# A change to a kernel

A Trainium2 kernel in raw Bass. Each change is traced through the code before it is run; then its result is given, and at the end why.

## The inputs

From the reference program:

~~~python
kernel_name = 'mk_hybrid_d1_jaxref_r8_3efc69'
~~~

The reference program's inputs, by name, type and shape:

~~~text
L0_attn_a_x: float32 [16, 256, 128]
L0_attn_a_Wq: float32 [128, 128]
L0_attn_a_bq: float32 [128]
L0_attn_a_Wk: float32 [128, 128]
L0_attn_a_bk: float32 [128]
L0_attn_a_Wv: float32 [128, 128]
L0_attn_a_bv: float32 [128]
L0_attn_a_Wo: float32 [128, 128]
L0_attn_a_bo: float32 [128]
L0_attn_a_nrope_freq: float32 [1]
L0_attn_b_attn_w: float32 [384, 128]
L0_attn_b_attn_b: float32 [384]
L0_attn_b_out_w: float32 [128, 128]
L0_attn_b_out_b: float32 [128]
L0_ffn_w1_w: float32 [512, 128]
L0_ffn_w1_s: float32 [512]
L0_ffn_w2_w: float32 [512, 128]
L0_ffn_w2_s: float32 [512]
L0_ffn_h1_w: float32 [512, 512]
L0_ffn_h1_s: float32 [512]
L0_ffn_h2_w: float32 [512, 512]
L0_ffn_h2_s: float32 [512]
L0_ffn_w3_w: float32 [128, 512]
L0_ffn_w3_s: float32 [128]
~~~

## The kernel

This version passes the check below. Parts that the changes do not touch are left out, as marked.

~~~python
from contextlib import ExitStack
import concourse.bass as bass
import numpy as np
from concourse import mybir
F32 = mybir.dt.float32
F32R = mybir.dt.float32r
BF16 = mybir.dt.bfloat16
I32 = mybir.dt.int32
ALU = mybir.AluOpType
ACT = mybir.ActivationFunctionType
AX = mybir.AxisListType
P = 128
# ... lines 13 to 15 left out
TILES = TOK // P
# ... lines 17 to 33 left out
COLS = {}
for _name, _n in (("s1", KC), ("s2", KC), ("h1s", KC), ("h2s", KC), ("b_content", 1), ("b_spatial", 1), ("b_swapped", 1),
                  ("bq_b", 1), ("bk_b", 1), ("freq", 1), ("exponent", 1), ("sign", 1), ("factor", 1), ("w3s", 1)):
    COLS[_name] = (sum(n for _, n in COLS.values()), _n)
N_COLS = sum(n for _, n in COLS.values())
# ... lines 39 to 43 left out
    def after(self, n):
        return Block(self.pair + (self.odd + n) // 2, (self.odd + n) % 2)
# ... lines 46 to 50 left out
def is_block(b, t):
    return isinstance(b.t, int) and b.t == t
def build(nc, io):
    ctx = ExitStack()
    with ctx:
# ... lines 56 to 60 left out
        banks5 = ctx.enter_context(nc.psum_tensor("banks5", [P, 5, 512], F32))
        banks = [banks5[:, i, :] for i in range(5)]
        banks3 = ctx.enter_context(nc.psum_tensor("banks3", [P, 3, 512], F32))
        X = sb("X", [P, B * T // P, E])
        ident = sb("ident", [P, P])
# ... lines 66 to 78 left out
        def col(name, i=0):
            at, _ = COLS[name]
# ... lines 81 to 97 left out
        def pool_constants(pool):
# ... lines 99 to 101 left out
            nc.gpsimd.memset(ident[:, :], 0.0).then_inc(s_const, 1)
            pool.wait_ge(s_const, 4)
            nc.gpsimd.affine_select(out=ident[:, :], in_=ident[:, :], compare_op=ALU.not_equal, fill=1.0,
                                    base=0, pattern=[[-1, P]], channel_multiplier=1).then_inc(s_const, 1)
        CONSTANTS = 5
        class Norm:
# ... lines 108 to 115 left out
            def dve(self, dve, b, first):
                self.dve_stats(dve, b)
                self.dve_apply(dve, b, first)
# ... lines 119 to 125 left out
            def dve_apply(self, dve, b, first):
                t = b.t
                dve.wait_ge(self.rstd, t + 1)
                if not first:
# ... lines 130 to 152 left out
            def pe(self, pe, b, bank):
                pe.wait_ge(self.xn, TILES * (b.t + 1))
                for s in range(TILES):
                    last = nc.tensor.transpose(bank[:, s * P:(s + 1) * P], xn[:, s, :], ident[:, :])
# ... lines 157 to 159 left out
        def mm(out, lhsT, rhs, start=True, stop=True):
            return nc.tensor.matmul(out, lhsT, rhs, start=start, stop=stop)
        def project(bank, w, xT):
            return mm(bank[:, :], w, xT)
        def token_major(bank, xT, w):
            for s in range(TILES):
                last = mm(bank[:, s * P:(s + 1) * P], xT[:, s * P:(s + 1) * P], w)
# ... lines 167 to 169 left out
        def wait(engine, semaphore, value):
            if not isinstance(value, int) or value > 0:
                engine.wait_ge(semaphore, value)
        LAST = BLOCKS - 1
        FIRST_BLOCK, SECOND_BLOCK = Block(0, 0), Block(0, 1)
# ... lines 175 to 195 left out
        def pool_b_constants(pool):
            nc.gpsimd.memset(constant_rows[:, :, :], 0.0).then_inc(s_cr, 1)
            nc.gpsimd.memset(ident_b[:, :], 0.0).then_inc(s_cp, 1)
            nc.gpsimd.memset(mask[:, :, :], 0.0).then_inc(s_cp, 1)
            pool.wait_ge(s_cr, 1)
            nc.gpsimd.memset(constant_rows[0:1, 1, :], 1.0).then_inc(s_cr, 1)
            pool.wait_ge(s_cp, 2)
            nc.gpsimd.affine_select(out=ident_b[:, :], in_=ident_b[:, :], compare_op=ALU.not_equal, fill=1.0,
                                    base=0, pattern=[[-1, P]], channel_multiplier=1).then_inc(s_cp, 1)
            nc.gpsimd.affine_select(out=mask[:, 0:3:2, :], in_=mask[:, 0:3:2, :], compare_op=ALU.is_ge, fill=MASKED,
                                    base=0, pattern=[[0, 2], [-1, P]], channel_multiplier=1).then_inc(s_cp, 1)
# ... lines 207 to 213 left out
        def attention_a(link):
# ... lines 215 to 238 left out
            o_bank = banks3[:, 2, :]
# ... lines 240 to 249 left out
            s_v = sem("a_v_product")
            s_st = sem("a_rope_straight")
            s_tu = sem("a_rope_turned")
# ... lines 253 to 257 left out
            s_vr = sem("a_v_ready")
# ... lines 259 to 263 left out
            s_pc = [sem(f"a_probabilities_copied{h}") for h in range(HA)]
            s_pv = sem("a_values_weighted")
            s_oc = sem("a_outputs_copied")
            s_y = sem("a_projected")
            s_bo = sem("a_bias_added_to_x")
            s_half = sem("a_x_updated_by_first_head")
            s_done = sem("a_x_updated")
            def sp_program(sp):
                sp.dma_start(wA[:, :, :], io["wA"].rearrange("p (w e) -> p w e", e=E)).then_inc(s_w, 16)
                sp.dma_start(X[:, TILES:2 * TILES, :], x_dram[:, TILES:2 * TILES, :]).then_inc(s_x1, 16)
                sp.dma_start(rows[:, :, :], io["rows"].rearrange("p (r e) -> p r e", e=E)).then_inc(s_in, 16)
                for n in (FIRST_BLOCK, SECOND_BLOCK):
                    ffn["sp_piece"](sp, n, True)
                sp.dma_start(X[:, 2 * TILES:, :], x_dram[:, 2 * TILES:, :]).then_inc(s_x2, 16)
                blocks = [Block(i // 2, i % 2) for i in range(BLOCKS)]
                for n in blocks:
                    sp_moves(sp, n)
                    if n.t >= 1:
                        for piece in blocks[2:4] if n.t == 1 else blocks[n.t + 2:n.t + 3]:
                            ffn["sp_piece"](sp, piece, False)
# ... lines 284 to 289 stand in the diff
                sp.wait_ge(s_co, t + 1)
                for i, to in enumerate((qT, kT)):
                    sp.dma_start(to[n.odd][0:P:2, :], content[HALF_P * i:HALF_P * (i + 1), :]).then_inc(s_mc, 16)
                sp.wait_ge(s_ro, t + 1)
                for i, to in enumerate((qT, kT)):
                    sp.dma_start(to[n.odd][1:P:2, :], spatial[HALF_P * i:HALF_P * (i + 1), :]).then_inc(s_ms, 16)
            def pool_tables(pool):
                nc.gpsimd.iota(posi[:, :], pattern=[[1, T]], base=0, channel_multiplier=0).then_inc(s_tab, 1)
                pool.wait_ge(s_cols, 16)
                pool.wait_ge(s_tabd, 3)
                nc.gpsimd.tensor_tensor(tcol[:, 3:4], tcol[:, 2:3], col("exponent"), ALU.pow).then_inc(s_tab, 1)
            def act_tables(act):
                act.wait_ge(s_cols, 16)
                nc.scalar.activation(tcol[:, 0:1], col("freq"), ACT.Exp, scale=-1.0).then_inc(s_taba, 1)
                act.wait_ge(s_tabd, 6)
                nc.scalar.activation(tab[1][:, :], tab[0][:, :], ACT.Sin).then_inc(s_taba, 1)
                nc.scalar.activation(tab[2][:, :], tab[3][:, :], ACT.Sin).then_inc(s_taba, 1)
            def dve_tables(dve):
                dve.wait_ge(s_cols, 16)
                nc.vector.tensor_tensor(b_content[:, :], col("b_content"), col("factor"), ALU.mult).then_inc(s_bc, 1)
# ... lines 310 to 314 left out
                nc.vector.tensor_scalar(tcol[:, 2:3], tcol[:, 4:5], SDT_L, MIN_L * BASE_FREQUENCY,
                                        ALU.mult, ALU.add).then_inc(s_tabd, 1)
            def dve_angles(dve):
                dve.wait_ge(s_tab, 2)
                nc.vector.tensor_copy(tab[1][:, :], posi[:, :]).then_inc(s_tabd, 1)
                dve.wait_ge(s_tabd, 4)
                nc.vector.tensor_scalar(tab[2][:, :], tab[1][:, :], tcol[:, 3:4], float(ANGLE_STEP / 2),
                                        ALU.mult, ALU.mult).then_inc(s_tabd, 1)
                dve.wait_ge(s_tabd, 5)
                nc.vector.tensor_scalar_min(tab[0][:, :], tab[2][:, :], BELOW_PI)
                nc.vector.tensor_scalar(tab[3][:, :], tab[2][:, :], -1.0, float(np.pi / 2),
                                        ALU.mult, ALU.add).then_inc(s_tabd, 1)
            def dve_products(dve):
                dve.wait_ge(s_taba, 3)
                dve.wait_ge(s_cols, 16)
                nc.vector.tensor_tensor(tab[0][:, :], tab[1][:, :], tab[2][:, :], ALU.mult).then_inc(s_tabd, 1)
                nc.vector.tensor_tensor(tab[3][:, :], tab[1][:, :], tab[1][:, :], ALU.mult).then_inc(s_tabd, 1)
                dve.wait_ge(s_tabd, 8)
                nc.vector.tensor_scalar(S[:, :], tab[0][:, :], col("sign"), 2.0, ALU.mult, ALU.mult).then_inc(s_tr, 1)
                nc.vector.tensor_scalar(tab[1][:, :], tab[3][:, :], col("factor"), -2.0,
# ... lines 335 to 342 stand in the diff
                project(misc, wA[:, W_SWAPPED, :], xnT[n.odd][:, :]).then_inc(s_wr, 1)
            def pe_content(pe, n):
                wait(pe, s_co, n.t)
                project(content_bank, wA[:, W_CONTENT, :], xnT[n.odd][:, :]).then_inc(s_wc, 1)
# ... lines 347 to 354 stand in the diff
                    pe.wait_ge(s_mc, 16 * MOVES * (b.t + 1))
                    pe.wait_ge(s_ms, 16 * MOVES * (b.t + 1))
                wait(pe, s_ex, UNITS * b.t + HA * s)
                for qt in range(2):
                    for h in range(HA):
                        at = slice(DA * h, DA * (h + 1))
                        last = mm(score[:, h, qt * T:(qt + 1) * T],
                                  qT[b.odd][at, s * T + qt * P:s * T + (qt + 1) * P],
                                  kT[b.odd][at, s * T:(s + 1) * T])
                last.then_inc(s_sc, 1)
            def pe_probT(pe, b, s, h):
                pe.wait_ge(s_ex, UNITS * b.t + HA * s + h + 1)
                wait(pe, s_pc[h], SEQS * b.t + s)
                for kc in range(2):
                    for qt in range(2):
                        last = nc.tensor.transpose(pT_bank[h][:, kc * T + qt * P:kc * T + (qt + 1) * P],
                                                   prob[s][:, h, qt, kc * P:(kc + 1) * P], ident[:, :])
                last.then_inc(s_pt[h], 1)
            def pe_pv(pe, b, s):
                for h in range(HA):
                    pe.wait_ge(s_pc[h], SEQS * b.t + s + 1)
                if s == 0:
                    wait(pe, s_oc, b.t)
                    pe.wait_ge(s_vr, b.t + 1)
                for kc in range(2):
                    for h in range(HA):
                        at = slice(DA * h, DA * (h + 1))
                        last = mm(o_bank[at, s * T:(s + 1) * T], v[b.odd][:, 2 * s + kc, at], probT[h][:, kc, :],
                                  start=kc == 0, stop=kc == 1)
                last.then_inc(s_pv, 1)
            def pe_out(pe, b, bank0=content_bank, bank1=spatial_bank):
                pe.wait_ge(s_oc, b.t + 1)
                for s in range(TILES):
                    for h, bank in enumerate((bank0, bank1)):
                        at = slice(DA * h, DA * (h + 1))
                        last = mm(bank[:, s * P:(s + 1) * P], oT[at, s * P:(s + 1) * P], wA[at, WO, :])
                last.then_inc(s_y, 1)
            def pe_body(pe, b, before, one, two):
                n1, n2 = b.after(1), b.after(2)
                nxt = link["next"]
# ... lines 395 to 400 stand in the diff
                if before:
                    pe.wait_ge(s_co, b.t + 2)
                    pe.wait_ge(s_st, b.t + 2)
                    if two:
                        pe_out(pe, b.after(-1))
                    else:
                        pe.wait_ge(s_vr, BLOCKS)
                        pe_out(pe, b.after(-1), content_bank, misc)
                if one:
                    pe_scores(pe, n1, 0)
                if two:
                    pe_T(pe, n2)
                else:
                    nxt["pe_T"](pe, FIRST_BLOCK)
                for h in range(HA):
                    pe_probT(pe, b, 1, h)
                if two:
                    pe_swapped(pe, n2)
                    if before:
                        pe.wait_ge(s_half, b.t)
                    pe_content(pe, n2)
                    if before:
                        pe.wait_ge(s_done, b.t)
                    pe_spatial(pe, n2)
                else:
                    pe.wait_ge(s_done, b.t)
                    ffn["pe_total"](pe)
# ... lines 428 to 445 stand in the diff
            def pe_last(pe, parts):
                nxt = link["next"]
                pe_scores(pe, LAST_BLOCK, 1)
                for h in range(HA):
                    pe_probT(pe, LAST_BLOCK, 0, h)
                nxt["pe_gate"](pe, FIRST_BLOCK, 0, parts)
                pe_pv(pe, LAST_BLOCK, 0)
                pe_out(pe, LAST_BLOCK.after(-1), pT_bank[0], pT_bank[1])
                pe.wait_ge(s_ex, UNITS * BLOCKS)
                nxt["pe_gate"](pe, FIRST_BLOCK, 1, parts)
                pe.wait_ge(s_done, BLOCKS - 1)
                for h in range(HA):
                    pe_probT(pe, LAST_BLOCK, 1, h)
                nxt["pe_gate"](pe, FIRST_BLOCK, 2, parts)
                pe_pv(pe, LAST_BLOCK, 1)
                nxt["pe_T"](pe, SECOND_BLOCK)
                nxt["pe_gate"](pe, FIRST_BLOCK, 3, parts)
            def pe_tail(pe, at, c):
                if (at, c) == ("first", 0):
                    pe.wait_ge(link["next"]["split_written"], 2)
                    pe_out(pe, LAST_BLOCK, o_bank, spatial_bank)
# ... lines 467 to 469 left out
            def act_content(act, n):
                act.wait_ge(s_wc, n.t + 1)
                wait(act, s_mc, 16 * MOVES * n.t)
                nc.scalar.activation(content[:, :], content_bank[:, :], ACT.Identity, bias=b_content[:, :],
                                     scale=col("factor")).then_inc(s_co, 1)
            def act_exp(act, b, s):
                act.wait_ge(s_nm, SEQS * b.t + s + 1)
                wait(act, s_in_, b.t - 1)
                for h in range(HA):
                    wait(act, s_pt[h], SEQS * (b.t - 1) + s + 1)
# ... lines 480 to 484 left out
            def act_probT(act, b, s, h):
                act.wait_ge(s_pt[h], SEQS * b.t + s + 1)
                wait(act, s_pv, SEQS * b.t + s)
                nc.scalar.activation(probT[h][:, :, :], pT_bank[h][:, :].rearrange("p (k q) -> p k q", k=2),
                                     ACT.Copy).then_inc(s_pc[h], 1)
            def act_out(act, b):
                act.wait_ge(s_pv, SEQS * (b.t + 1))
                wait(act, s_y, b.t)
                nc.scalar.activation(oT[:, :], o_bank[:, :], ACT.Copy).then_inc(s_oc, 1)
            def act_body(act, b, before, one, two):
                n1, n2 = b.after(1), b.after(2)
# ... lines 496 to 498 left out
                if two and not is_block(b, 0):
                    ffn["beside"]["act"](act, n2)
                for h in range(HA):
                    act_probT(act, b, 0, h)
                act_exp(act, b, 1)
                if two:
                    norm.act_apply(act, n2)
                    act_xT(act, n2)
                for h in range(HA):
                    act_probT(act, b, 1, h)
                if not two:
                    nxt["act_xhi"](act, FIRST_BLOCK)
                if one:
                    act_exp(act, n1, 0)
                if two:
                    act_content(act, n2)
                if is_block(b, 0):
                    ffn["beside"]["act"](act, n2)
            def act_program(act):
                act_xT(act, FIRST_BLOCK)
                nc.scalar.preload_act_table(ACT.Exp)
# ... lines 520 to 529 stand in the diff
                act_out(act, LAST_BLOCK.after(-1))
                for h in range(HA):
                    act_probT(act, LAST_BLOCK, 0, h)
                nxt["act_tanh"](act, FIRST_BLOCK, 0)
                act_exp(act, LAST_BLOCK, 1)
                nxt["act_tanh"](act, FIRST_BLOCK, 1)
                for h in range(HA):
                    act_probT(act, LAST_BLOCK, 1, h)
                nxt["act_tanh"](act, FIRST_BLOCK, 2)
                act_out(act, LAST_BLOCK)
                nxt["act_xhi"](act, SECOND_BLOCK)
                nxt["act_tanh"](act, FIRST_BLOCK, 3)
            def as_seqs(ap):
                return ap.rearrange("p (s t) -> p s t", s=SEQS)
            def dve_swapped(dve, n):
                dve.wait_ge(s_wr, n.t + 1)
                wait(dve, s_ro, n.t)
                nc.vector.scalar_tensor_tensor(
                    out=as_seqs(turned[:, :]), in0=as_seqs(misc[:, :]), scalar=col("b_swapped"),
                    in1=S[:, :].unsqueeze(1).to_broadcast([P, SEQS, T]), op0=ALU.add, op1=ALU.mult).then_inc(s_tu, 1)
            def dve_spatial(dve, n):
                dve.wait_ge(s_ws, n.t + 1)
                wait(dve, s_ro, n.t)
                nc.vector.scalar_tensor_tensor(
                    out=as_seqs(straight[:, :]), in0=as_seqs(spatial_bank[:, :]), scalar=col("b_spatial"),
                    in1=C[:, :].unsqueeze(1).to_broadcast([P, SEQS, T]), op0=ALU.add, op1=ALU.mult).then_inc(s_st, 1)
            def dve_v(dve, n):
                dve.wait_ge(s_v, n.t + 1)
                nc.vector.tensor_tensor(v[n.odd][:, :, :], tiles_of(misc), row4("bv"), ALU.add).then_inc(s_vr, 1)
            def dve_max(dve, b, s):
                dve.wait_ge(s_sc, SEQS * b.t + s + 1)
                wait(dve, s_ex, UNITS * (b.t - 1) + HA * (s + 1))
                nc.vector.reduce_max(nm[s][:, :, :], score[:, :, :].rearrange("p h (q k) -> p h q k", q=2),
                                     AX.X, negate=True).then_inc(s_nm, 1)
# ... lines 564 to 570 left out
                for s in range(TILES):
                    x = X[:, bass.ds(TILES * b.t + s, 1), :]
                    last = nc.vector.scalar_tensor_tensor(
                        out=x, in0=tiles_of(bank)[:, s:s + 1, :], scalar=inv[b.odd][:, s // 2, h, s % 2:s % 2 + 1],
                        in1=x, op0=ALU.mult, op1=ALU.add)
                last.then_inc(s_done if h else s_half, 1)
            def dve_body(dve, b, before, one, two):
                n1, n2 = b.after(1), b.after(2)
                nxt = link["next"]
                if two:
                    norm.dve_stats(dve, n2)
                else:
                    ffn["beside"]["dve"](dve, n1)
                    ffn["dve_total"](dve)
                    nxt["norm"].dve_stats(dve, FIRST_BLOCK)
                dve_max(dve, b, 1)
                if one:
                    dve_v(dve, n1)
                if not two:
                    norm.dve_free(dve)
# ... lines 591 to 632 stand in the diff
                nxt = link["next"]
                dve_max(dve, LAST_BLOCK, 1)
                nxt["norm"].dve_stats(dve, b1)
                dve_inverse(dve, LAST_BLOCK.after(-1))
                nxt["dve_gate"](dve, b0, 0)
                for h in range(HA):
                    dve_update(dve, LAST_BLOCK.after(-1), h, pT_bank[h])
                nxt["dve_gate"](dve, b0, 1)
                nxt["dve_gate"](dve, b0, 2)
                nxt["norm"].dve_apply(dve, b1, False)
                nxt["dve_gate"](dve, b0, 3)
                nxt["dve_xlo"](dve, b1)
            def dve_tail(dve, c):
                if c == 0:
                    dve_inverse(dve, LAST_BLOCK)
                    dve_update(dve, LAST_BLOCK, 0, o_bank)
                    dve_update(dve, LAST_BLOCK, 1, spatial_bank)
            def pool_rope(pool, n):
                pool.wait_ge(s_st, n.t + 1)
                pool.wait_ge(s_tu, n.t + 1)
                wait(pool, s_ms, 16 * MOVES * n.t)
                nc.gpsimd.tensor_tensor(spatial[:, :], straight[:, :], turned[:, :], ALU.add).then_inc(s_ro, 1)
            def pool_body(pool, b, before, one, two):
                if two:
                    norm.pool(pool, b.after(2), True)
                    norm.pool_shift(pool, b.after(2))
# ... lines 659 to 669 stand in the diff
                    ffn["beside"]["pool"](pool, b.after(2))
# ... lines 671 to 680 stand in the diff
                nxt = link["next"]
                pool.wait_ge(s_nm, SEQS * BLOCKS)
                nc.gpsimd.tensor_tensor(xblk(LAST), xblk(LAST), row4("bo"), ALU.add).then_inc(s_bo, 1)
                nxt["norm"].pool(pool, b1)
                for c in range(KC):
                    nxt["pool_hlo"](pool, b0, c)
            return Stage(done=s_done, sp=sp_program, act_tables=act_tables, act=act_program, dve_tables=dve_tables,
                         dve=dve_program, dve_tail=dve_tail, pool_tables=pool_tables, pool=pool_program, pe=pe_program,
                         pe_last=pe_last, pe_tail=pe_tail, act_tail=lambda act, c: None, pool_tail=lambda pool, c: None)
        ffn = {}
        GENERAL = ((0, 0), (0, 1), (1, 0))
        WHOLE = ((0, 0), (0, 1))
        def ffn_weights():
            whi = sb("whi", [P, WCOLS], F32R)
            wlo = sb("wlo", [P, WCOLS], F32R)
            piece = 704
            stage = sb("w_stage", [P, 2, piece])
            s_w = [sem(f"f_weights_loaded{i}") for i in range(2)]
            s_hi = sem("f_weights_hi")
            s_lo = sem("f_weights_lo")
# ... lines 701 to 723 left out
            def dve_piece(dve, b):
                dve.wait_ge(s_lo, b.t + 1)
                wait(dve, s_sm, b.t)
# ... lines 727 to 729 left out
            def dve_scales(dve):
# ... lines 731 to 742 left out
            def pe_total(pe):
                pe.wait_ge(s_cnt, 1)
                pe.wait_ge(s_sc, 3)
                mm(banks[1][0:1, 0:1], some_row[:, :], ones[:, :]).then_inc(s_all, 1)
            ffn["beside"] = {"act": act_piece, "dve": dve_piece, "pool": pool_piece}
            ffn.update(flag=flag, s_flag=s_flag, whi=whi, wlo=wlo, s_lo=s_lo, n=n, sc=sc, s_sc=s_sc)
            at = 0
            for name, k, m in (("w1", 1, HID), ("w2", 1, HID), ("h1", KC, HID), ("h2", KC, HID), ("w3", KC, E)):
                ffn[name] = [w[:, at:at + k * m].rearrange("p (k m) -> p k m", k=k) for w in (whi, wlo)]
                at += k * m
            ffn.update(dve_total=dve_total, dve_flag=dve_flag, pe_total=pe_total, dve_scales=dve_scales, sp_piece=sp_piece)
        def feed_forward(layer, link):
# ... lines 755 to 760 left out
            th, uu, hf, gf, yT, sc = (ffn[k] for k in ("th", "u", "hf", "gf", "yT", "sc"))
# ... lines 762 to 782 left out
            def product(out, w, x, kcs, sl, parts):
                terms = [(w[i][:, kc, sl], x[j][kc]) for kc in range(kcs) for i, j in parts]
                for n, (l, r) in enumerate(terms):
                    last = mm(out, l, r, start=n == 0, stop=n == len(terms) - 1)
                return last
            def pe_gate(pe, n, c, parts, pair=None):
# ... lines 789 to 796 left out
                elif c >= 2:
                    pe.wait_ge(s_hf[c % 2], 2 * t + c // 2)
                sl = slice(c * P, (c + 1) * P)
                product(a_bank[slot][:, :], ffn["w1"], x, 1, sl, parts)
                product(b_bank[slot][:, :], ffn["w2"], x, 1, sl, parts).then_inc(s_ab, 1)
            def pe_hidden(pe, b, second, parts, beside=None):
                t = b.t
                x = (g1hi, g1lo) if second else (hhi[b.odd], hlo[b.odd])
                w = ffn["h2" if second else "h1"]
                ready = s_glo if second else s_hlo
                for c in range(KC):
                    pe.wait_ge(s_ghi[c % 2], 4 * t + 2 * second + c // 2)
                    for kc in range(KC):
                        if c == 0:
                            pe.wait_ge(ready[kc % 2], (4 * t if second else 2 * t) + kc // 2 + 1)
                        for n, (i, j) in enumerate(parts):
                            last = mm(z_bank[c % 2], w[i][:, kc, c * P:(c + 1) * P], x[j][:, kc, :],
                                      start=kc == 0 and n == 0, stop=kc == KC - 1 and n == len(parts) - 1)
                    last.then_inc(s_z, 1)
                    if beside:
                        beside(c)
            def pe_down(pe, b, parts):
                t = b.t
                for kc in range(KC):
                    pe.wait_ge(s_glo[kc % 2], 4 * t + 2 + kc // 2 + 1)
                    for n, (i, j) in enumerate(parts):
                        last = mm(y_bank, ffn["w3"][i][:, kc, :], (g2hi, g2lo)[j][:, kc, :],
                                  start=kc == 0 and n == 0, stop=kc == KC - 1 and n == len(parts) - 1)
                last.then_inc(s_y, 1)
            def pe_yT(pe, b):
                pe.wait_ge(s_ys, b.t + 1)
                for s in range(TILES):
                    last = nc.tensor.transpose(y_bank[:, s * P:(s + 1) * P], yT[:, s * P:(s + 1) * P], ident[:, :])
                last.then_inc(s_yt, 1)
            def pe_T(pe, n):
                norm.pe(pe, n, t_bank)
            def pe_blocks(pe, parts):
                prev, nxt = link["prev"], link["next"]
                def body(pe, b, before, one, two):
                    n1, n2 = b.after(1), b.after(2)
                    def beside_first(c):
                        if one:
                            pe_gate(pe, n1, c, parts)
                        if is_block(b, 0):
                            prev["pe_tail"](pe, "first", c)
                        if nxt:
                            nxt["pe_front"](pe, b, "first", c)
                    def beside_second(c):
                        if before and c == 0:
                            pe_yT(pe, b.after(-1))
                        if two and c == 2:
                            pe_T(pe, n2)
# ... lines 849 to 883 left out
            def act_body(act, b, before, one, two):
                nxt = link["next"]
                n1, n2 = b.after(1), b.after(2)
                for c in range(KC):
                    act_gelu(act, b, False, c)
                    if one:
                        act_tanh(act, n1, c)
                    if nxt:
                        nxt["act_front"](act, b, "first", c)
# ... lines 893 to 900 left out
            def act_down(act, b):
                act.wait_ge(s_y, b.t + 1)
                wait(act, s_yt, b.t)
# ... lines 904 to 935 left out
            def dve_body(dve, b, before, one, two):
                prev, nxt = link["prev"], link["next"]
                n1, n2 = b.after(1), b.after(2)
                for c in range(KC):
                    if nxt:
                        nxt["dve_front"](dve, b, "first", c)
                    if one:
                        dve_gate(dve, n1, c)
# ... lines 944 to 982 left out
            def pool_body(pool, b, before, one, two):
                prev, nxt = link["prev"], link["next"]
                for c in range(KC):
                    pool_glo(pool, b, False, c)
                    for gate in GATES_BEHIND[c]:
                        if gate == KC - 1 and is_block(b, 0):
                            prev["pool_tail"](pool, "first")
# ... lines 990 to 993 left out
                    if nxt:
                        nxt["pool_front"](pool, b, "first", c)
# ... lines 996 to 1006 left out
            return Stage(done=s_done, norm=norm, products=s_z, hi_written=s_ghi, gates_read=s_hf, split_written=s_xlo,
                         pe_T=pe_T, pe_gate=pe_gate, pe_blocks=pe_blocks, pe_tail=pe_tail, act_xhi=act_xhi,
                         act_tanh=act_tanh, act=act_program, act_tail=act_tail, dve_xlo=dve_xlo, dve_gate=dve_gate, dve_hlo=dve_hlo,
                         dve=dve_program, dve_tail=dve_tail, dve_down=dve_down, pool_hlo=pool_hlo, pool=pool_program)
        def attention_b(link):
# ... lines 1012 to 1031 left out
            o_bank = banks3[:, 2, :]
# ... lines 1033 to 1036 left out
            s_hi, s_lo, s_vr = sem("b_hi_ready"), sem("b_lo_ready"), sem("b_v_ready")
            s_st = [sem(f"b_rows_stored{i}") for i in range(2)]
            s_ld = [[sem(f"b_rows_loaded{half}_{i}") for i in range(2)] for half in range(HALVES)]
# ... lines 1040 to 1044 left out
            s_ml = [[sem(f"b_max_rows_loaded{half}_{i}") for i in range(2)] for half in range(HALVES)]
# ... lines 1046 to 1074 left out
            def pe_T(pe, n):
                norm.pe(pe, n, misc)
# ... lines 1077 to 1082 left out
            def pe_v(pe, n, tiles=range(TILES)):
                for s in tiles:
                    last = mm(misc[:, s * P:(s + 1) * P], xnT[n.odd][:, s * P:(s + 1) * P], wB[:, WV, :])
                if s == TILES - 1:
                    last.then_inc(s_v, 1)
# ... lines 1088 to 1090 left out
            def pe_first(pe, m, n, pairs):
# ... lines 1092 to 1096 left out
                for p in pairs:
                    wait(pe, s_red, UNITS * m.t + PAIRS * n - p)
                for qt, into in ((1, slice(P, 3 * P)), (0, slice(0, P))):
                    for p in pairs:
                        for j in (2 * p, 2 * p + 1):
                            mm(first_pass[:, j, into], q[rows_of(j), g, at + qt * P:at + (qt + 1) * P],
                               k[rows_of(j), g, at:at + (qt + 1) * P], start=qt == 1, stop=False)
                for p in pairs:
                    for j in (2 * p, 2 * p + 1):
                        out = first_pass[:, j, 0:3 * P].rearrange("p (c k) -> p c k", c=3)
                        last = mm(out[:, 0:3:2, :], ident_b[:, :], mask[:, 0:3:2, :], start=False, stop=True)
                    last.then_inc(s_p1, 1)
            def pe_maxT(pe, m, half):
                pe.wait_ge(s_mx, 2 * (HALVES * m.t + half + 1))
                for s in range(SEQS):
                    for qt in range(2):
                        tile = 2 * s + qt
                        last = nc.tensor.transpose(misc[0:2 * GROUPS, tile * P:(tile + 1) * P],
                                                   mx[half][:, s, qt, :, :], ident[:, :])
# ... lines 1116 to 1118 left out
            def pe_second(pe, b, n, p):
# ... lines 1120 to 1124 left out
                else:
                    wait(pe, s_ex, UNITS * b.t + PAIRS * n + p)
# ... lines 1127 to 1129 left out
                for i, j in heads:
                    out = banks2[:, i, 0:3 * P].rearrange("p (c q) -> p c q", c=3)
                    mm(out[:, 0:3:2, :], ks[b.odd][rows_of(j), g, at:at + P], qs[b.odd][rows_of(j), g, at:at + T])
                for i, j in heads:
                    last = mm(banks2[:, i, P:2 * P], ks[b.odd][rows_of(j), g, at + P:at + T],
                              qs[b.odd][rows_of(j), g, at + P:at + T])
                last.then_inc(s_p2, 1)
            def pe_values(pe, b, n):
# ... lines 1138 to 1141 left out
                if s == 0:
                    wait(pe, s_oc, GROUPS * b.t + g)
                if n == 0:
                    pe.wait_ge(s_vr, b.t + 1)
                for kc in range(2):
                    for j in range(GROUPS):
                        pr = prob[n % 2][:, j // 2, :, j % 2, :]
                        last = mm(o_bank[QUART * j:QUART * j + REP, s * T + kc * P:(s + 1) * T],
# ... lines 1150 to 1152 left out
            def pe_values_in_parts(pe, b, n):
# ... lines 1154 to 1156 left out
                for p, done in ((0, s_pv0), (1, s_pv)):
                    pe.wait_ge(s_ms, UNITS * b.t + PAIRS * n + p + 1)
                    for kc in range(2):
                        for j in (2 * p, 2 * p + 1):
                            pr = prob[n % 2][:, p, :, j % 2, :]
                            last = mm(o_bank[QUART * j:QUART * j + REP, s * T + kc * P:(s + 1) * T],
# ... lines 1163 to 1165 left out
            def pe_step(pe, b, n, before, one, two, parts=None):
                prev, nxt = link["prev"], link["next"]
                n1, n2 = b.after(1), b.after(2)
# ... lines 1169 to 1174 left out
                if one:
                    pe_first(pe, n1, n, (1,))
# ... lines 1177 to 1181 left out
                if one:
                    pe_first(pe, n1, n, (0,))
                if is_block(b, 0) and n == 1:
                    pe.wait_ge(prev["done"], BLOCKS)
                if not one and n > 2:
                    if n == 3:
                        pe.wait_ge(nxt["split_written"], 1)
                    for _ in range(2):
                        mm(misc[:, :], ident_b[:, :], mask[:, :, :].rearrange("p g k -> p (g k)"))
                if n:
                    pe_values(pe, b, n - 1)
                elif before:
# ... lines 1194 to 1199 left out
                if not one and n == T_AT:
                    pe.wait_ge(s_nm, HALVES * BLOCKS)
                    nxt["pe_T"](pe, FIRST_BLOCK)
                if not one and n in GATE_AT:
                    nxt["pe_gate"](pe, FIRST_BLOCK, GATE_AT[n], parts, HEAD_PAIR)
            def pe_between(pe, b, n, before, two):
                n1, n2 = b.after(1), b.after(2)
# ... lines 1207 to 1209 left out
                if two and n == T_AT:
                    pe.wait_ge(s_nm, HALVES * (b.t + 1))
                    pe_T(pe, n2)
# ... lines 1213 to 1216 left out
                if n == V_AT:
# ... lines 1218 to 1221 left out
                    pe_v(pe, n1, range(TILES // 2))
                if n == V_AT + 1:
                    pe_v(pe, n1, range(TILES // 2, TILES))
                if n == MAX0_AT:
                    pe.wait_ge(s_vr, b.t + 2)
                    pe_maxT(pe, n1, 0)
# ... lines 1228 to 1235 left out
            def pe_front(pe, b, at, c):
                if is_block(b, LAST - 1):
                    if at == "first" and c == 1:
                        pe.wait_ge(s_wB, 16)
                        pe.wait_ge(link["prev"]["split_written"], BLOCKS)
                        pe_T(pe, FIRST_BLOCK)
                    if at == "first" and c == 2:
                        pe_q(pe, FIRST_BLOCK)
                    if at == "first" and c == 3:
                        pe_k(pe, FIRST_BLOCK)
                    if at == "second" and c == 0:
                        pe.wait_ge(s_lo, 2)
                        pe_v(pe, FIRST_BLOCK)
                    if at == "second" and c == 2:
                        pe.wait_ge(s_vr, 1)
                        pe_T(pe, SECOND_BLOCK)
                    if at == "second" and c == 3:
                        pe_q(pe, SECOND_BLOCK)
                if is_block(b, LAST) and (at, c) == ("first", 0):
                    pe_k(pe, SECOND_BLOCK)
                if is_block(b, LAST):
                    if at == "first" and c == 0:
# ... lines 1258 to 1260 left out
                    pe_first(pe, FIRST_BLOCK, c if at == "first" else HALF + c, (1, 0))
# ... lines 1262 to 1269 left out
            def pe_last(pe, parts):
# ... lines 1271 to 1276 left out
                nxt["pe_T"](pe, SECOND_BLOCK)
            def pe_tail(pe, at, c):
                if (at, c) == ("second", KC - 1):
                    pe.wait_ge(s_oc, GROUPS * BLOCKS)
                    pe_out(pe, LAST_BLOCK, o_bank)
# ... lines 1282 to 1284 left out
            def act_hi(act, n, k):
                act.wait_ge(s_k if k else s_q, n.t + 1)
                wait(act, s_st[1 - n.odd], STORES * (n.pair + n.odd))
                nc.scalar.activation(split["k_hi" if k else "q_hi"][:, :], misc[:, :], ACT.Identity,
                                     bias=col("bk_b" if k else "bq_b")).then_inc(s_hi, 1)
            def act_exp(act, b, n, p):
# ... lines 1291 to 1293 left out
                elif p == 0:
                    wait(act, s_pv, STEPS * b.t + n - 1)
# ... lines 1296 to 1298 left out
            def act_out(act, b, g):
                act.wait_ge(s_pv, STEPS * b.t + SEQS * (g + 1))
                if g == 0:
                    wait(act, s_os, 16 * b.t)
                nc.scalar.activation(o_sb[:, g, :], o_bank[:, :], ACT.Copy).then_inc(s_oc, 1)
            def act_max(act, m, half):
                act.wait_ge(s_mt, HALVES * m.t + half + 1)
                wait(act, s_ml[half][1 - m.odd], 16 * (m.pair + m.odd))
# ... lines 1307 to 1312 left out
            def act_body(act, b, before, one, two):
                prev, nxt = link["prev"], link["next"]
                n1, n2 = b.after(1), b.after(2)
                for n in range(STEPS):
# ... lines 1317 to 1327 left out
                    if one and n == MAX0_AT:
                        act_max(act, n1, 0)
# ... lines 1330 to 1332 left out
                    if one and n == MAX0_AT:
                        act_max_rows(act, n1, 0)
# ... lines 1335 to 1347 left out
                if not one:
                    act_out(act, b, GROUPS - 1)
                    nxt["act_tanh"](act, FIRST_BLOCK, KC - 1, HEAD_PAIR)
                    nxt["act_xhi"](act, SECOND_BLOCK)
            def act_front(act, b, at, c):
                if is_block(b, LAST - 1):
                    n, c0 = (FIRST_BLOCK, 1) if at == "first" else (SECOND_BLOCK, 2)
# ... lines 1355 to 1358 left out
                if is_block(b, LAST) and (at, c) == ("first", 0):
                    act_hi(act, SECOND_BLOCK, 1)
# ... lines 1361 to 1374 left out
            def dve_v(dve, n):
                dve.wait_ge(s_v, n.t + 1)
                nc.vector.tensor_tensor(
                    va[n.odd][:, :, :, 0:DB], misc[:, :].rearrange("p (s h d) -> p s h d", s=TILES, h=HB),
                    row4("bv_b").rearrange("p s (h d) -> p s h d", h=HB), ALU.add).then_inc(s_vr, 1)
# ... lines 1380 to 1386 left out
            def dve_max(dve, m, half):
                dve.wait_ge(s_red, UNITS * m.t + UNITS // HALVES * (half + 1))
                wait(dve, s_mt, HALVES * (m.t - 1) + half + 1)
                part = seg[:, 2 * half:2 * half + 2, :, :, :]
                nc.vector.tensor_copy(mx[half][:, :, 0, :, :].rearrange("p s j g -> p g s j"),
                                      part[:, :, :, :, 0]).then_inc(s_mx, 1)
                nc.vector.tensor_tensor(mx[half][:, :, 1, :, :].rearrange("p s j g -> p g s j"),
                                        part[:, :, :, :, 1], part[:, :, :, :, 2], ALU.max).then_inc(s_mx, 1)
# ... lines 1395 to 1401 left out
            def dve_body(dve, b, before, one, two):
                prev, nxt = link["prev"], link["next"]
                n1, n2 = b.after(1), b.after(2)
                three = two and not is_block(b, LAST - 2)
                dve_max(dve, b, 1)
                for n in range(STEPS):
                    if is_block(b, 0) and n == 0:
                        norm.dve_stats(dve, n2)
                    elif two and n == 0:
# ... lines 1411 to 1413 left out
                    if one:
                        dve_first(dve, n1, n, (1,))
# ... lines 1416 to 1419 left out
                    if one and n == V_AT + 1:
                        dve_v(dve, n1)
                    if one and before and n == OUT_AT:
                        dve_down(dve, b.after(-1))
                    if one:
                        dve_first(dve, n1, n, (0,))
# ... lines 1426 to 1429 left out
                    if one and n == MAX0_AT - 2:
                        dve_max(dve, n1, 0)
# ... lines 1432 to 1436 left out
                    if not one and n == T_AT:
                        nxt["dve_xlo"](dve, FIRST_BLOCK)
                        nxt["norm"].dve_stats(dve, SECOND_BLOCK)
# ... lines 1440 to 1444 left out
                if not one:
                    nxt["norm"].dve_apply(dve, SECOND_BLOCK, False)
# ... lines 1447 to 1449 left out
                    nxt["dve_xlo"](dve, SECOND_BLOCK)
            def dve_front(dve, b, at, c):
# ... lines 1452 to 1457 left out
                if is_block(b, LAST - 1) and at == "first" and c == 3:
                    dve_lo(dve, FIRST_BLOCK, 0)
                    norm.dve_stats(dve, SECOND_BLOCK)
                if is_block(b, LAST - 1) and at == "between":
                    dve_lo(dve, FIRST_BLOCK, 1)
                if is_block(b, LAST - 1) and at == "second":
                    norm.dve_apply(dve, SECOND_BLOCK, False)
                    dve_v(dve, FIRST_BLOCK)
                    nc.vector.memset(va[1][:, :, :, DB:], 1.0).then_inc(s_c, 1)
                    dve_lo(dve, SECOND_BLOCK, 0)
                if is_block(b, LAST) and (at, c) == ("first", 0):
                    dve_lo(dve, SECOND_BLOCK, 1)
                if is_block(b, LAST) and at == "first":
                    dve_first(dve, FIRST_BLOCK, c, (1, 0))
                    if c == KC - 1:
                        dve_max(dve, FIRST_BLOCK, 0)
# ... lines 1474 to 1480 left out
            def dve_tail(dve, c):
                if c == 0:
                    dve_inverse(dve, LAST_BLOCK)
                if c == KC:
                    dve_down(dve, LAST_BLOCK, o_bank)
# ... lines 1486 to 1499 left out
            def pool_body(pool, b, before, one, two):
                nxt = link["next"]
                for n in range(STEPS):
# ... lines 1503 to 1512 left out
                    if not one and n == 3:
                        nxt["norm"].pool(pool, SECOND_BLOCK)
# ... lines 1515 to 1519 left out
            def pool_front(pool, b, at, c):
                if is_block(b, LAST - 2) and (at, c) == ("second", 1):
                    norm.pool(pool, FIRST_BLOCK)
                if is_block(b, LAST - 1) and (at, c) == ("first", KC - 1):
                    norm.pool(pool, SECOND_BLOCK)
# ... lines 1525 to 1529 left out
            def pool_tail(pool, c):
                if c == "first":
# ... lines 1532 to 1540 left out
            def sp_store_rows(sp, n, v, name):
                dram, parts = (q_dram, ("hi", "lo", "hi")) if name == "q" else (k_dram, ("hi", "hi", "lo"))
                sp.wait_ge(s_lo, v[f"{name}_lo"])
                for c, part in enumerate(parts):
                    sp.dma_start(dram[n.odd].ap()[:, c, :, :], split[f"{name}_{part}"][:, :].bitcast(F32))\
# ... lines 1546 to 1578 left out
            def sp_body(sp, b, before, one, two):
                n1, n2 = b.after(-1), b.after(2)
                out_at = out_values(sp, n1) if before else None
                rows_at = rows_values(sp, n2) if two else None
                if before:
                    sp_out_store(sp, n1, out_at)
# ... lines 1585 to 1588 left out
                if before:
                    sp_inverse_store(sp, n1, out_at)
                if two:
                    sp_store_rows(sp, n2, rows_at, "k")
                if before:
                    sp_inverse_load(sp, n1, out_at)
                if two:
                    sp_load_rows(sp, n2, rows_at, False)
            def sp_program(sp):
                sp.wait_ge(s_i, 16 * 4)
                for n in (FIRST_BLOCK, SECOND_BLOCK):
# ... lines 1600 to 1615 left out
        for name, made in (("th", "tanh"), ("u", "gate"), ("hf", "hidden"), ("gf", "gelu")):
            ffn[name] = [sb(f"f_{made}{i}", [P, TOK]) for i in range(2)]
# ... lines 1618 to 1629 left out
        links = [{"prev": None, "next": None} for _ in range(4)]
# ... lines 1631 to 1634 left out
        ffn["yT"] = sb("f_yT", [P, TOK])
# ... lines 1636 to 1649 left out
        def pe_load_flag(pe):
            pe.wait_ge(ffn["s_lo"], ffn["n"])
            pe.wait_ge(ffn["s_flag"], 1)
            ffn["flag_value"] = pe.value_load(ffn["flag"][0:1, 0:1], min_val=0, max_val=P * WCOLS)
        ffn["pe_load_flag"] = pe_load_flag
        def pe_either(pe, program):
            with pe.If(ffn["flag_value"] == 0):
# ... lines 1657 to 1661 left out
        def _(sp):
# ... lines 1663 to 1668 left out
        def _(act):
# ... lines 1670 to 1674 left out
        def _(dve):
# ... lines 1676 to 1680 left out
        def _(pool):
# ... lines 1682 to 1686 left out
        def _(pe):
# ... lines 1688 to 1740 left out
~~~

## The check

Each version is built for the chip and then run in the instruction-level simulator with its race detector on. The run must end, and the outputs must be finite and agree with the reference within bounds. A version can fail by a data race, a semaphore race, a deadlock, NaN or inf, wrong values, a read of memory that it has not written, or a refusal by the build. The simulator fills memory that was never written with NaN and refuses most reads of bytes that still belong to an earlier tile.

## Change 1, to the kernel above

~~~diff
--- before.py
+++ after.py
@@ -284,6 +284,7 @@
             UNITS = SEQS * HA
             MOVES = 2
             HALF_P = P // 2
+            WARM = 12
             def sp_moves(sp, n):
                 t = n.t
                 wait(sp, s_sc, SEQS * (t - 1))
@@ -335,8 +336,11 @@
                                         ALU.mult, ALU.mult).then_inc(s_tabd, 1)
                 dve.wait_ge(s_tabd, 9)
                 nc.vector.tensor_scalar_add(C[:, :], tab[1][:, :], col("factor")).then_inc(s_tr, 1)
-            def pe_T(pe, n):
-                wait(pe, s_vr, n.t)
+            def pe_T(pe, n, first=False):
+                if first:
+                    wait(pe, s_tu, n.t)
+                else:
+                    wait(pe, s_vr, n.t)
                 norm.pe(pe, n, misc)
             def pe_swapped(pe, n):
                 pe.wait_ge(s_xT, n.t + 1)
@@ -347,8 +351,8 @@
             def pe_spatial(pe, n):
                 wait(pe, s_st, n.t)
                 project(spatial_bank, wA[:, W_SPATIAL, :], xnT[n.odd][:, :]).then_inc(s_ws, 1)
-            def pe_v(pe, n):
-                pe.wait_ge(s_tu, n.t + 1)
+            def pe_v(pe, n, behind=1):
+                pe.wait_ge(s_tu, n.t + behind)
                 token_major(misc, xnT[n.odd][:, :], wA[:, WV, :]).then_inc(s_v, 1)
             def pe_scores(pe, b, s):
                 if s == 0:
@@ -395,6 +399,8 @@
                 pe_scores(pe, b, 1)
                 for h in range(HA):
                     pe_probT(pe, b, 0, h)
+                if is_block(b, 0):
+                    pe.wait_ge(s_vr, 1)
                 if one:
                     pe_v(pe, n1)
                 pe_pv(pe, b, 0)
@@ -428,18 +434,20 @@
                 pe_pv(pe, b, 1)
             def pe_program(pe):
                 pe.wait_ge(s_const, CONSTANTS)
+                b0, b1 = FIRST_BLOCK, SECOND_BLOCK
+                for _ in range(WARM):
+                    mm(o_bank[:, 0:P], ident[:, :], ident[:, :])
+                pe_T(pe, b0)
                 pe.wait_ge(s_w, 16)
-                b0, b1 = FIRST_BLOCK, SECOND_BLOCK
-                pe_T(pe, b0)
                 pe_swapped(pe, b0)
                 pe_spatial(pe, b0)
                 pe_content(pe, b0)
-                pe_v(pe, b0)
-                pe_T(pe, b1)
-                pe_scores(pe, b0, 0)
+                pe_T(pe, b1, True)
                 pe_swapped(pe, b1)
                 pe_spatial(pe, b1)
+                pe_scores(pe, b0, 0)
                 pe_content(pe, b1)
+                pe_v(pe, b0, 2)
                 pe_body(pe, b0, False, True, True)
                 run_inner(pe, pe_body)
                 ffn["pe_load_flag"](pe)
@@ -520,10 +528,10 @@
                 act.wait_ge(s_bc, 1)
                 act_content(act, FIRST_BLOCK)
                 act_xT(act, SECOND_BLOCK)
-                ffn["beside"]["act"](act, FIRST_BLOCK)
+                for n in (FIRST_BLOCK, SECOND_BLOCK):
+                    ffn["beside"]["act"](act, n)
+                act_content(act, SECOND_BLOCK)
                 act_exp(act, FIRST_BLOCK, 0)
-                act_content(act, SECOND_BLOCK)
-                ffn["beside"]["act"](act, SECOND_BLOCK)
                 act_body(act, FIRST_BLOCK, False, True, True)
                 run_inner(act, act_body)
                 nxt = link["next"]
@@ -591,42 +599,41 @@
                     nxt["norm"].dve_apply(dve, FIRST_BLOCK, True)
                 if before:
                     dve_inverse(dve, b.after(-1))
-                if two and not is_block(b, 0):
-                    ffn["beside"]["dve"](dve, n1)
+                if two:
+                    ffn["beside"]["dve"](dve, b if is_block(b, 0) else n1)
                 if before:
                     dve_update(dve, b.after(-1), 0, content_bank)
                 if one:
                     dve_max(dve, n1, 0)
                 if before:
                     dve_update(dve, b.after(-1), 1, spatial_bank if two else misc)
+                else:
+                    ffn["beside"]["dve"](dve, n1)
                 if two:
                     dve_swapped(dve, n2)
                     dve_spatial(dve, n2)
                 else:
                     ffn["dve_flag"](dve)
                     nxt["dve_xlo"](dve, FIRST_BLOCK)
-                if is_block(b, 0):
-                    ffn["beside"]["dve"](dve, b)
-                    ffn["beside"]["dve"](dve, n1)
             def dve_program(dve):
                 b0, b1 = Block(0, 0), Block(0, 1)
                 dve.wait_ge(s_x0, 16)
                 norm.dve_stats(dve, b0)
                 dve_angles(dve)
                 norm.dve_apply(dve, b0, True)
-                dve_products(dve)
                 dve.wait_ge(s_x1, 16)
                 norm.dve_stats(dve, b1)
+                dve_products(dve)
                 dve.wait_ge(s_tr, 2)
                 dve_swapped(dve, b0)
                 dve_spatial(dve, b0)
                 norm.dve_apply(dve, b1, False)
+                ffn["dve_scales"](dve)
+                dve_swapped(dve, b1)
+                dve_spatial(dve, b1)
+                dve_max(dve, b0, 0)
                 dve.wait_ge(s_in, 16)
                 dve_v(dve, b0)
-                ffn["dve_scales"](dve)
-                dve_max(dve, b0, 0)
-                dve_swapped(dve, b1)
-                dve_spatial(dve, b1)
                 dve.wait_ge(s_x2, 16)
                 dve_body(dve, b0, False, True, True)
                 run_inner(dve, dve_body)
@@ -659,11 +666,10 @@
                 nc.gpsimd.tensor_tensor(xblk(b.t), xblk(b.t), row4("bo"), ALU.add).then_inc(s_bo, 1)
                 if not two:
                     link["next"]["norm"].pool(pool, FIRST_BLOCK)
+                if two and not is_block(b, 0):
+                    ffn["beside"]["pool"](pool, b.after(2))
                 if is_block(b, 0):
-                    ffn["beside"]["pool"](pool, b)
-                    ffn["beside"]["pool"](pool, b.after(1))
-                elif two:
-                    ffn["beside"]["pool"](pool, b.after(2))
+                    pool_b_constants(pool)
                 if two:
                     pool_rope(pool, b.after(2))
                 if is_block(b, 0):
@@ -671,10 +677,11 @@
             def pool_program(pool):
                 b0, b1 = Block(0, 0), Block(0, 1)
                 norm.pool(pool, b0)
-                pool_b_constants(pool)
                 norm.pool(pool, b1)
                 pool_rope(pool, b0)
                 pool_rope(pool, b1)
+                for n in (b0, b1):
+                    ffn["beside"]["pool"](pool, n)
                 pool.wait_ge(s_in, 16)
                 pool_body(pool, b0, False, True, True)
                 run_inner(pool, pool_body)
~~~

### Trace

1. Hunks in order.
   - `WARM = 12`: a constant.
   - `pe_T(..., first=False)`: with `first`, waits `s_tu >= n.t` in place of `s_vr`; bank `misc`.
   - `pe_v(..., behind=1)`: `s_tu` threshold; `misc`, `s_v`.
   - `pe_body`: block 0 waits `s_vr >= 1` before `pe_v(pe, n1)`.
   - `pe_program`: 12 matmuls into `o_bank[:, 0:P]`; block 0's T ahead of `s_w`; block 0's V after block 1's content; scores(b0,0) after spatial(b1).
   - `act_program`: both weight pieces, then content(b1), then exp(b0,0).
   - `dve_body`: pieces 0 and 1 of block 0 move earlier.
   - `dve_program`: `dve_products` after stats(b1); scales, swapped, spatial and max ahead of `s_in` and `dve_v`.
   - `pool_body`, `pool_program`: pieces 0 and 1 move into the program; `pool_b_constants` moves into block 0's body.

2. Warm matmuls. Do they read unwritten memory or spoil a bank? `pe.wait_ge(s_const, CONSTANTS)` waits for 5, and the final `affine_select` on `ident` makes the fifth increment. Operands are fp32 [128,128] in SBUF, and the output is 128 fp32 columns of one bank. The first printed use of `o_bank` is `pe_pv`, on the same engine, with `start=kc == 0`. The Trainium skill's PSUM page says such a first matmul clears the bits over its bank and quadrants and overwrites, and that PSUM writes land in issue order. The two heads occupy rows 0:64 and 64:128 if DA is 64, which this change leaves alone. No stale sum survives.

3. `misc` at start-up, in PE order: T(b0), swapped(b0), T(b1), swapped(b1), V(b0), V(b1), T(b2).
   - swapped(b0) waits `s_xT >= 1`, so ACT has copied T(b0).
   - T(b1) with `first` waits `s_tu >= 1`: `dve_swapped(b0)` has read `misc`.
   - swapped(b1) waits `s_xT >= 2`.
   - V(b0) with `behind=2` waits `s_tu >= 2`: `dve_swapped(b1)` has read it.
   - V(b1) would wait only `s_tu >= 2`, already met. Could it overwrite V(b0) before DVE reads it? The added `pe.wait_ge(s_vr, 1)` stands directly before it, and `dve_v(b0)` makes that increment.
   - T(b2) waits `s_vr >= 2`.
   For a middle block, b=3: V(4) waits `s_tu >= 5`, and swapped(4) followed T(4), which waited `s_vr >= 4`. Every overwrite has its reader's increment.

4. Does V(b0), now late, still find its `xnT[0]`? The next writer of that slot is `act_xT` for block 2, fed by T(b2). PE issues T(b2) after both V products and after `s_vr >= 2`. Block 1's `act_xT` fills `xnT[1]`. The slot is intact.

5. Deadlock at the start. PE T(b1) needs `s_tu` 1: `dve_swapped(b0)` stands before `dve_apply(b1)`, and T(b1) then needs that apply. The apply's wait on T(b0) is met. spatial(b1) needs `s_st` 1. scores(b0,0) needs `s_mc` and `s_ms` of 32, from SP's moves of block 0, which wait `s_co` 1 and `s_ro` 1; Pool's first rope needs only `s_st` and `s_tu` of 1. content(b1) needs `s_co` 1. V(b0) needs `s_tu` 2, from DVE's swapped(b1), which needs `s_wr` 2 and `s_ro` 1. No link points back.

6. DVE against PE. max(b0,0) precedes `dve_v(b0)`, and scores(b0,0) precedes V(b0), so the orders agree. DVE spatial(b1) precedes max(b0,0), and PE issues spatial(b1) before scores. ACT content(b1) now precedes exp(b0,0), and content(b1) on PE does not wait for `s_ex`. scores(b0,1) waits `s_ex >= 2`, which exp(b0,0) supplies once `s_nm` is 1. `s_vr` 1 needs `dve_v(b0)`, ahead of `dve_body`. This closes.

7. Weight pieces. Does Pool, doing pieces 0 and 1 ahead of its body, close a cycle? Pool reaches them after rope(b1), which needs `s_tu` and `s_st` of 2 and `s_ms` 32, all from step 5. ACT does both pieces after `act_xT(b1)`; the loads were issued by SP before the moves. The bodies of `act_piece` and `pool_piece` are left out. If piece 1 on Pool waits for DVE's piece 0, DVE reaches that after stats(b2), max(b0,1) and V(b1) in `dve_body`; of these V(b1) needs `s_v` 2 and max needs `s_sc` 2, and neither needs `pool_body`. DVE piece 0 needs `s_lo` 1. max(b1,0) then needs scores(b1,0), whose `s_ms` 64 rests on rope(b1), already past. No printed cycle.

8. Piece numbering. Pool: 0 and 1 in the program, 2 in block 0's body by the unchanged `ffn["beside"]["pool"](pool, b.after(2))` after the rope, then `b.after(2)` = 3 for block 1. DVE: block 0 does `b` (0) and, in the `else` of `if before`, `n1` (1); block 1 does `n1` = 2. Only block 0 has `before` False in the printed calls. ACT: 0, 1, then 2 at the end of block 0. Each sequence rises by one, matching `s_lo >= b.t + 1`.

9. `dve_products` moved. Tables bring `s_tabd` to 3, angles to 6, the two products to 8, then `wait 8`, the next increment gives 9, `wait 9`. The counts hold. It still waits `s_taba` 3, and `s_tr` 2 is still awaited before `dve_swapped(b0)`. Stats(b1) follows `s_x1`.

10. `s_in` now comes after `dve_scales`. Does that routine read `rows`? Its lines are left out; the scale names `s1`, `s2`, `h1s`, `h2s`, `w3s` are in `COLS`, and `dve_tables` waits `s_cols`. `row4("bv")` in `dve_v` stays behind `s_in`. Nothing printed is exposed.

11. `pool_b_constants` moved. Its internal waits `s_cr` 1 and `s_cp` 2 travel with it. The printed readers of `ident_b` and `mask` are in attention b, stages later; attention b's SP program waits `s_i` at 64. Pool still writes them in block 0 of the first stage. Whether some early queue waits on `s_cr` is in left-out lines; the printed `sp_program` does not.

12. Forecast. The riskiest new access is V(b1) writing `misc` over V(b0), closed by `pe.wait_ge(s_vr, 1)` in block 0's body. The remaining doubt is in the unseen piece, scale and constant lines. No fault follows from the printed code, so a pass is expected.

Verdict before the run: it passes the check (chance of passing: 83 in 100).

### Result

The version passed the check. It also gave the right result on a Trainium2 chip.

## Why change 1 passed

A near version failed with a data race:

~~~text
PsumBankConflict: PSUM bank conflict (core 0): PE WRITE(banks5) and the earlier DVE READ(banks5) both use PSUM bank 1, partitions 0-31, and nothing orders them: the earlier instruction is DVE instruction #46 and engine PE is only synchronized with DVE instructions through #45.
Prior Instruction I-2207 : DVE TensorTensor wait:S[a_v_product]>=1 out=[dt.float32@a_v0_set:[[512, 128], [1, 512]]] in=[dt.float32@banks5_set+512:[[2560, 128], [1, 512]], dt.float32@rows_set:[[512, 128], [0, 4], [1, 128]]] op=AluOpType.add  update:S[a_v_ready]++1
[cut]
~~~

From that version to this one:

~~~diff
--- before.py
+++ after.py
@@ -400,4 +400,6 @@
                 for h in range(HA):
                     pe_probT(pe, b, 0, h)
+                if is_block(b, 0):
+                    pe.wait_ge(s_vr, 1)
                 if one:
                     pe_v(pe, n1)
~~~

The riskiest place is the bank `misc`. The change moves `pe_v(pe, b0, 2)` to the end of the start-up, so block 0's V is the last product in `misc` before `pe_body` issues V of block 1.

`pe_v(pe, n1)` waits `s_tu >= 2`, but V of block 0 already waited for that value, so the wait orders nothing new. `pe_scores(pe, b, 1)` and `pe_probT` wait on `s_ex`. That chain reaches back through `s_nm` to `dve_max(dve, b0, 0)`, which DVE issues before `dve_v(dve, b0)`. Only the added `pe.wait_ge(s_vr, 1)` shows that `dve_v` has read the bank.

The near version lacks exactly that wait. Its message names I-2207, the DVE add with `S[a_v_product]>=1` reading `banks5_set+512` (bank 1) and updating `a_v_ready`: this is `dve_v` of block 0. PE is synchronized only through #45, and the read is #46. The PE write is cut from the message; it is likely V of block 1.

Before the change, `pe_T(pe, b1)` followed V of block 0 and its `wait(pe, s_vr, n.t)` gave this order.

The deciding rule, that two engines may not use one bank and quadrant unordered, is in the message and in the Trainium skill's PSUM page.

The trace in hindsight. The forecast was right. Step 3 decided it: V of block 1 "would wait only `s_tu >= 2`, already met", and the added `s_vr` wait closes the gap; step 12 named the same access, and the near version fails there. Recounted: `s_ms` 32 for block 0's scores and 64 for block 1's, `s_tabd` 3, 6, 8, 9, and `s_tu >= 5` for V of block 4 all hold. The copy behind `s_xT` in steps 3 and 4, the piece bodies in step 7, `dve_scales` in step 10 and other users of `s_cr` in step 11 rested on left-out lines; the pass settles those doubts for this version.

To carry over. When products that share a PSUM bank are reordered, check for each overwrite that its wait counts the last reader of that bank in the new order; a threshold that an earlier instruction on the same queue already waited for orders nothing new.
